# A change to a kernel

A Trainium2 kernel in raw Bass. Each change is traced through the code before it is run; then its result is given, and at the end why.

## The inputs

From the reference program:

~~~python
kernel_name = 'mk_flamingo_gated_d2_seqx_r8_4d34d0'
~~~

The reference program's inputs, by name, type and shape:

~~~text
x: float32 [32, 128, 128]
ctx_1024: float32 [32, 77, 128]
mask_BxS2_bf1: bool [32, 77]
g_xattn: float32 [2]
g_ffn: float32 [2]
L0_xattn_W_q: float32 [16, 128, 8]
L0_xattn_W_k: float32 [16, 128, 8]
L0_xattn_W_v: float32 [16, 128, 8]
L0_xattn_W_o: float32 [128, 128]
L0_xattn_b_o: float32 [128]
L0_ffn_w1: float32 [512, 128]
L0_ffn_conv_w: float32 [512, 1, 3]
L0_ffn_conv_b: float32 [512]
L0_ffn_w2: float32 [128, 512]
L1_xattn_g_x: float32 [128]
L1_xattn_b_x: float32 [128]
L1_xattn_g_l: float32 [128]
L1_xattn_b_l: float32 [128]
L1_xattn_Wq: float32 [128, 1024]
L1_xattn_Wkv: float32 [128, 2048]
L1_xattn_Wout: float32 [1024, 128]
L1_xattn_g_o: float32 [128]
L1_xattn_b_o: float32 [128]
L1_ffn_Wg: float32 [8, 128]
L1_ffn_W1: float32 [8, 256, 128]
L1_ffn_W2: float32 [8, 256, 128]
L1_ffn_W3: float32 [8, 128, 256]
~~~

## The kernel

This version passes the check below. Parts that the changes do not touch are left out, as marked.

~~~python
import concourse.bass as bass
from concourse import mybir
from contextlib import ExitStack
FP32 = mybir.dt.float32
FP16 = mybir.dt.float16
INT32 = mybir.dt.int32
UINT32 = mybir.dt.uint32
UINT8 = mybir.dt.uint8
ALU = mybir.AluOpType
ACT = mybir.ActivationFunctionType
AX = mybir.AxisListType
B, S, D = 32, 128, 128
# ... lines 13 to 22 left out
T = 256
ROW = 2 * 128 + 16
# ... lines 25 to 28 left out
CH = 4
NCH = B // CH
# ... lines 31 to 34 left out
AS = 1024.0
# ... lines 36 to 41 left out
def rsqrt(dve, link, out, var, t1, t2):
    link(dve.tensor_scalar(t1, var, EPS, None, ALU.add))
    link(dve.tensor_single_scalar(t2.bitcast(INT32), t1.bitcast(INT32), 1, ALU.arith_shift_right))
    link(dve.tensor_scalar(out.bitcast(INT32), t2.bitcast(INT32), -1.0, float(0x5F3759DF), ALU.mult, ALU.add))
    for _ in range(3):
        link(dve.scalar_tensor_tensor(t2, out, -0.5, out, ALU.mult, ALU.mult))
        link(dve.tensor_tensor(t2, t2, t1, ALU.mult))
        link(dve.scalar_tensor_tensor(out, t2, 1.5, out, ALU.add, ALU.mult))
def row_statistics(dve, link, w, bn):
    for b in range(B):
        last = dve.bn_stats(bn[:, b], w.X[:, b])
    link(last)
    for b in range(B):
        last = dve.bn_aggr(w.mv[:, b], bn[:, b])
    link(last)
def linker(eng, sem, base=0):
    n = [0]
    def link(ins):
        n[0] += 1
        ins.then_inc(sem, 1)
        eng.wait_ge(sem, base + n[0])
    return link
class Memory:
# ... lines 65 to 72 left out
    def sem(self, name):
        if self.spent is None:
            return self.stack.enter_context(self.nc.semaphore(f"{self.tag}_{name}"))
        self.spent.append(self.nc.alloc_semaphore(f"{self.tag}_{name}"))
        return self.spent[-1]
    def block(self):
        return self.stack.enter_context(self.nc.Block())
def setup(nc, a, w, bank):
    with Memory(nc, "setup", w.spent) as m:
# ... lines 82 to 93 left out
        rows = m.sb("rows", [128, 3, D])
# ... lines 95 to 104 left out
        rows_in, blank_in, tile_i = m.sem("rows_in"), m.sem("blank_in"), m.sb("tile_i", [1, TILES], INT32)
        x_in = [m.sem(f"x_in{i}") for i in range(4)]
        ctx_in, l0_in, ffn_in, l1_in, moe_in, small_in = (
            m.sem(n) for n in ("ctx_in", "l0_in", "ffn_in", "l1_in", "moe_in", "small_in"))
        made, tanh_done, summed, quant_done, chain, tiles_done, hi_done, lo_done, plain_hi, mask_done, pchain = (
            m.sem(n) for n in ("made", "tanh_done", "summed", "quant_done", "chain", "tiles_done", "hi_done",
# ... lines 111 to 137 left out
        def tile_bank(k, src):
            p, t, n = src.shape
# ... lines 140 to 142 left out
        def product_heads(g):
            first = 2 * HG * (g // 2) + g % 2
            return slice(first, first + 2 * HG - 1, 2)
        @block.sync
        def _(sp):
# ... lines 148 to 150 left out
            for i, src in enumerate((a["w1"], a["w2"])):
                sp.dma_start(nat_moe[:, i], src.rearrange("e (m p) d -> p (e m) d", p=128)).then_inc(moe_in, 16)
# ... lines 153 to 162 left out
        def _(act):
# ... lines 164 to 171 left out
            for dst, src in ((nat_q0, a["q0"]), (nat_k0, a["k0"]), (nat_v0, a["v0"])):
                act.dma_start(dst[:].rearrange("d (h k) -> d h k", k=DK0), src.rearrange("h d k -> d h k")).then_inc(l0_in, 16)
# ... lines 174 to 176 left out
            for i, src in enumerate((a["bo0"], a["go1"], a["bo1"])):
                act.dma_start(rows[:, i], src.rearrange("(o n) -> o n", o=1).broadcast_to([128, D])).then_inc(small_in, 16)
            for i, src in enumerate((a["gl1"], a["bl1"], a["gx1"], a["bx1"])):
                act.dma_start(w.gb[:, i:i + 1], src.rearrange("(n o) -> n o", o=1)).then_inc(small_in, 16)
# ... lines 181 to 188 left out
            act.activation(comp[:, 0], nat_q0[:], ACT.Copy, scale=WS).then_inc(plain_hi, 1)
            act.activation(comp[:, 2], nat_k0[:], ACT.Copy, scale=WS).then_inc(plain_hi, 1)
            act.activation(w.v0h[:], nat_v0[:], ACT.Copy, scale=WS).then_inc(plain_hi, 1)
            for k, (src, _, hi, _, scale) in enumerate(tiles):
                if k == FIRST_L1:
                    act.wait_ge(l1_in, 80)
                    act.activation(w.v1h[:], nat_v1[:], ACT.Copy, scale=WS).then_inc(plain_hi, 1)
                    act.activation(w.o1h[:], nat_o1[:], ACT.Copy, scale=WS).then_inc(plain_hi, 1)
                act.wait_ge(tiles_done, k + 1)
                act.activation(hi, tile_bank(k, src), ACT.Copy, scale=scale).then_inc(hi_done, 1)
            for g in range(G):
                act.wait_ge(tiles_done, NT + g + 1)
                act.activation(w.ah[:, product_heads(g)], product_bank(g), ACT.Copy,
                               scale=AS * DK1 ** -0.5).then_inc(hi_done, 1)
        @block.tensor
        def _(pe):
# ... lines 205 to 207 left out
            for k, (src, stage, _, _, _) in enumerate(tiles):
                if stage == LD_L1:
                    pe.wait_ge(l1_in, 80)
                elif stage == LD_MOE:
                    pe.wait_ge(moe_in, 48)
                elif stage == LD_SMALL:
                    pe.wait_ge(small_in, 12 * 16)
                    pe.wait_ge(mask_done, 1)
                elif stage == TAPS:
                    pe.wait_ge(quant_done, 2)
                elif stage == QUANT:
# ... lines 219 to 223 left out
                p, t, n = src.shape
                dst = tile_bank(k, src)
                for i in range(t):
                    last = pe.transpose(dst[:, i, :], src[:, i, :], w.ident[0:p, 0:p])
                last.then_inc(tiles_done, 1)
            pe.wait_ge(hi_done, L1_TILES)
            for g in range(G):
                pe.wait_ge(hi_done, NT + g - NB + 1)
                pe.wait_ge(lo_done, lows(NT + g - NB + 1))
                for i in range(HG):
                    half, t = slice(DK1 * (g % 2), DK1 * (g % 2) + DK1), HG * (g // 2) + i
# ... lines 235 to 238 left out
        def _(pool):
# ... lines 240 to 264 left out
            pool.tensor_scalar(mask_f[:, 0], mask_f[:, 0], -1.0, -MASKED, ALU.add, ALU.mult).then_inc(mask_done, 1)
            pool.tensor_copy(w.mask01[:].rearrange("p b c -> p (b c)"), mask_rows[:]).then_inc(mask_done, 1)
        @block.vector
        def _(dve):
# ... lines 269 to 277 left out
            rsqrt(dve, link, w.rstd[:], w.mv[:, :, 1], t1[:], t2[:])
            dve.wait_ge(ffn_in, 64)
            link(dve.tensor_reduce(absum[:], nat_f[:], AX.X, ALU.add, apply_absolute_value=True))
            dve.sem_inc(summed, 1)
# ... lines 282 to 284 left out
            for i in (1, 0):
                link(dve.tensor_scalar(nat_f[:, i], nat_f[:, i], winv[:, i:i + 1], ROUND, ALU.mult, ALU.add))
                link(dve.tensor_scalar(nat_f[:, i], nat_f[:, i], ROUND, 1.0, ALU.subtract, ALU.min))
# ... lines 288 to 297 left out
            dve.sem_inc(quant_done, 1)
# ... lines 299 to 301 left out
            dve.tensor_scalar(w.bias0[:], rows[:, 0], tanhs[:, 0:1], None, ALU.mult)
            dve.tensor_scalar(w.gain1[:], rows[:, 1], tanhs[:, 1:2], None, ALU.mult)
            dve.tensor_scalar(w.bias1[:], rows[:, 2], tanhs[:, 1:2], None, ALU.mult)
# ... lines 305 to 314 left out
            link(dve.scalar_tensor_tensor(comp[:, 1], nat_q0[:], WS, comp[:, 0], ALU.mult, ALU.subtract))
            link(dve.scalar_tensor_tensor(comp[:, 3], nat_k0[:], WS, comp[:, 2], ALU.mult, ALU.subtract))
            dve.scalar_tensor_tensor(w.v0l[:], nat_v0[:], WS, w.v0h[:], ALU.mult, ALU.subtract)
# ... lines 318 to 320 left out
                    dve.tensor_copy(dst[:, i], heads[:, i].unsqueeze(2).broadcast_to([128, G, PARTS, DK0]))
            for k, (src, _, hi, lo, scale) in enumerate(tiles):
                if k == FIRST_L1:
                    dve.wait_ge(plain_hi, 5)
                    dve.wait_ge(l1_in, 80)
                    dve.scalar_tensor_tensor(w.v1l[:], nat_v1[:], WS, w.v1h[:], ALU.mult, ALU.subtract)
                    dve.scalar_tensor_tensor(w.o1l[:].rearrange("p t d -> p (t d)"), nat_o1[:].rearrange("p t d -> p (t d)"), WS,
                                             w.o1h[:].rearrange("p t d -> p (t d)"), ALU.mult, ALU.subtract)
                if lo is not None:
                    dve.wait_ge(hi_done, k + 1)
                    dve.scalar_tensor_tensor(lo, tile_bank(k, src), scale, hi, ALU.mult, ALU.subtract).then_inc(lo_done, 1)
            for g in range(G):
                dve.wait_ge(hi_done, NT + g + 1)
                dve.scalar_tensor_tensor(w.al[:, product_heads(g)], product_bank(g), AS * DK1 ** -0.5,
                                         w.ah[:, product_heads(g)], ALU.mult, ALU.subtract).then_inc(lo_done, 1)
class Split:
    def __init__(self, name, rows, src, hi, lo, by=None, mean=None, rstd=None, shift=None, gain=None, bias=None, depth=2):
        self.name, self.rows, self.src, self.hi, self.lo = name, rows, src, hi, lo
        self.by, self.mean, self.rstd, self.shift, self.gain, self.bias = by, mean, rstd, shift, gain, bias
        self.depth = depth
def split_transposed(nc, w, bank, tag, jobs, before=None, after=None):
    with Memory(nc, tag, w.spent) as m:
        for at, job in enumerate(jobs):
            n, rows = job.name, job.rows
# ... lines 345 to 351 stand in the diff
        def chunks(eng, job, body):
            if job.by == "vector" and job.depth == 2:
                with eng.Fori(0, NCH // 4) as i:
                    for n in range(4):
                        body(i * 4 + n, n % 2)
            else:
                for k in range(NCH):
                    body(k, k % job.depth)
        def normalise(eng, job, k, u):
# ... lines 361 to 371 stand in the diff
            if pre is not None:
                pre(dve, linker(dve, chain))
            for job in jobs:
                if job.by == "vector":
                    chunks(dve, job, lambda k, u: normalise(dve, job, k, u))
            if post is not None:
                post(dve, linker(dve, chain))
# ... lines 379 to 399 stand in the diff
                        if job.gain is None:
                            last = act.activation(dst, job.banks[u], ACT.Copy)
                        else:
# ... lines 403 to 422 stand in the diff
        q_high, k_high = m.sb("q_high", [128, 2, CH, S], FP16), m.sb("k_high", [128, 2, CH, C], FP16)
        q_done, q_hi, q_lo, k_done, k_hi, k_lo, v_done, v_hi, v_out, biased = (
            m.sem(n) for n in ("q_done", "q_hi", "q_lo", "k_done", "k_hi", "k_lo", "v_done", "v_hi", "v_out", "biased"))
        block = m.block()
        KC = CH * C
        q_bank = [bank[i][:, :] for i in range(HG)]
        k_bank = [bank[4 + i % 2][:, 0:KC] for i in range(HG)]
        v_bank = [bank[6 + u][0:C, :] for u in range(2)]
        @block.tensor
        def _(pe):
            pe.sem_inc(q_lo, HG)
            pe.sem_inc(k_lo, 2)
            pe.sem_inc(v_out, 2)
            with pe.Fori(0, NCH // 2) as i:
                for u in range(2):
                    chunk = bass.ds(i * (2 * CH) + CH * u, CH)
                    for g in range(HG):
                        n = HG * u + g
                        pe.wait_ge(q_lo, i * (2 * HG) + (n + 1))
                        for k, (wt, x) in enumerate(((w.q0h, xh), (w.q0l, xh), (w.q0h, xl))):
                            last = pe.matmul(q_bank[g], wt[:, g].rearrange("p j r d -> p (j r d)"), x[:, chunk, :],
                                             start=k == 0, stop=k == 2)
                        last.then_inc(q_done, 1)
# ... lines 446 to 451 left out
                    for c in range(CH):
                        one = bass.ds(i * (2 * CH) + (CH * u + c), 1)
                        for k, (x, wt) in enumerate(((ch, w.v0h), (ch, w.v0l), (cl, w.v0h))):
                            last = pe.matmul(v_bank[u][:, D * c:D * c + D], x[:, one, :], wt[:], start=k == 0, stop=k == 2)
                    last.then_inc(v_done, 1)
        @block.scalar
        def _(act):
            with act.Fori(0, NCH // 2) as i:
                for u in range(2):
                    for g in range(HG):
# ... lines 462 to 464 left out
                        act.activation(q_high[:, g % 2], q_bank[g].rearrange("p (c s) -> p c s", c=CH), ACT.Copy,
                                       scale=w.low_q[:]).then_inc(q_hi, 1)
                        act.wait_ge(k_done, i * (2 * HG) + (n + 1))
                        act.wait_ge(k_lo, i * (2 * HG) + (n + 1))
                        act.activation(k_high[:, g % 2], k_bank[g].rearrange("p (c s) -> p c s", c=CH), ACT.Copy,
                                       scale=w.low_k[:]).then_inc(k_hi, 1)
                    act.wait_ge(v_done, i * 2 + (u + 1))
                    for c in range(CH):
                        one = bass.ds(i * (2 * CH) + (CH * u + c), 1)
                        head = v_bank[u][:, D * c:D * c + D].rearrange("p (o h k) -> p o h k", o=1, k=DK0)
                        last = act.activation(vals[:, one, :, 0, 0:DK0], head, ACT.Copy, scale=1.0 / WS)
                    last.then_inc(v_hi, 1)
        @block.vector
        def _(dve):
            for i, value in enumerate((1.0, 0.0)):
                dve.memset(vals[:, :, :, i, DK0:DK0 + 1], value)
            with dve.Fori(0, NCH // 2) as i:
                for u in range(2):
                    chunk = bass.ds(i * (2 * CH) + CH * u, CH)
                    for g in range(HG):
                        n = HG * u + g
                        dve.wait_ge(q_hi, i * (2 * HG) + (n + 1))
                        dve.scalar_tensor_tensor(qst[:, g, chunk, :], q_bank[g].rearrange("p (c s) -> p c s", c=CH), SQ,
                                                 q_high[:, g % 2], ALU.mult, ALU.subtract).then_inc(q_lo, 1)
                        dve.wait_ge(k_hi, i * (2 * HG) + (n + 1))
                        dve.scalar_tensor_tensor(kst[:, g, chunk, :], k_bank[g].rearrange("p (c s) -> p c s", c=CH),
                                                 1.0 / WS, k_high[:, g % 2], ALU.mult, ALU.subtract).then_inc(k_lo, 1)
                    dve.wait_ge(v_hi, i * 2 + (u + 1))
                    for c in range(CH):
                        one = bass.ds(i * (2 * CH) + (CH * u + c), 1)
                        head = v_bank[u][:, D * c:D * c + D].rearrange("p (o h k) -> p o h k", o=1, k=DK0)
                        last = dve.scalar_tensor_tensor(vals[:, one, :, 1, 0:DK0], head, 1.0 / WS, vals[:, one, :, 0, 0:DK0],
                                                        ALU.mult, ALU.subtract)
                    last.then_inc(v_out, 1)
        @block.gpsimd
        def _(pool):
            for k in range(NCH):
                rows = w.X[:, CH * k:CH * k + CH, :]
                pool.tensor_tensor(rows, rows, w.bias0[:].unsqueeze(1).broadcast_to([S, CH, D]), ALU.add).then_inc(biased, 1)
def attention0(nc, w, bank, qst, kst, vals):
    with Memory(nc, "attention0") as m:
# ... lines 506 to 515 left out
        (scored, maxed, shifted, exped, p_split, mixed, totalled, inverted, normed, heads_hi, heads_lo, projected, added,
         bn_done) = (
            m.sem(n) for n in ("scored", "maxed", "shifted", "exped", "p_split", "mixed", "totalled", "inverted", "normed",
                               "heads_hi", "heads_lo", "projected", "added", "bn_done"))
        turned_in = [m.sem(f"turned_in{u}") for u in range(2)]
# ... lines 521 to 527 left out
        def rows(n):
            j = n % G
            return slice(32 * j, 32 * j + 32)
        @block.gpsimd
        def _(pool):
            for n in range(B * G):
# ... lines 534 to 536 left out
                pool.tensor_tensor(probs_l[:, n % SLOTS], probs[:, n % 2], probs_h[:, n % SLOTS], ALU.subtract).then_inc(p_split, 1)
# ... lines 538 to 547 left out
        def _(pe):
            def scores(pair):
                if pair:
                    pe.wait_ge(maxed, 2 * pair)
                for i in range(HG):
                    for n in units(pair):
                        ins = pe.matmul(score[n % 2][:, i], qst[rows(n), i, n // G, :], kst[rows(n), i, n // G, :],
# ... lines 555 to 557 left out
            def scores_by_key(pair):
# ... lines 559 to 561 left out
                for i in range(HG):
                    for n in units(pair):
                        pe.matmul(score_t[n % 4][:, i], kst[rows(n), i, n // G, :], qst[rows(n), i, n // G, :],
# ... lines 565 to 603 left out
        def _(act):
# ... lines 605 to 612 left out
            def heads_high(b):
                act.wait_ge(normed, b + 1)
# ... lines 615 to 624 left out
        def _(dve):
# ... lines 626 to 628 left out
            def normalise(b):
                dve.wait_ge(mixed, (b + 1) * G)
                dve.tensor_reduce(summed[:], mix.rearrange("p h i k -> p h k i"), AX.X, ALU.add).then_inc(totalled, 1)
                dve.wait_ge(totalled, b + 1)
                dve.reciprocal(recip[:], summed[:, :, DK0]).then_inc(inverted, 1)
                dve.wait_ge(inverted, b + 1)
                dve.tensor_tensor(heads_out[:, b % 2], summed[:, :, 0:DK0], recip[:].unsqueeze(2).broadcast_to([S, H, DK0]),
                                  ALU.mult).then_inc(normed, 1)
            def heads_low(b):
# ... lines 638 to 640 left out
                dve.tensor_tensor(heads_l[:, b % 2], heads_out[:, b % 2].rearrange("p h k -> p (h k)"), heads_h[:, b % 2],
                                  ALU.subtract).then_inc(heads_lo, 1)
            def residual(b):
                dve.wait_ge(projected, b + 1)
                dve.scalar_tensor_tensor(w.X[:, b, :], out_p, w.tg0[:], w.X[:, b, :], ALU.mult, ALU.add).then_inc(added, 1)
# ... lines 646 to 653 left out
            for pair in range(PAIRS):
# ... lines 655 to 662 left out
                if first and b >= 2:
                    normalise(b - 2)
# ... lines 665 to 668 left out
            for b in range(B - 2, B):
                normalise(b)
# ... lines 671 to 675 left out
def feed_forward0(nc, w, bank):
    with Memory(nc, "feed_forward0") as m:
        normed, rounded = m.sb("normed", [S, 2, CH, D]), m.sb("rounded", [S, 2, CH, D])
        amax, scale, step_of = m.sb("amax", [S, 2, CH]), m.sb("scale", [S, 2, CH]), m.sb("step_of", [S, 2, CH])
# ... lines 680 to 686 left out
        (rsqrt_done, normed_in, scales, rounded_in, quant, turned, rows_hi, rows_lo, conved, activated, silued, returned,
         scale_in, biased_in, whole_in, projected, added, chain, achain, out_scale_in) = (
            m.sem(n) for n in ("rsqrt_done", "normed_in", "scales", "rounded_in", "quant", "turned", "rows_hi", "rows_lo",
                               "conved", "activated", "silued", "returned", "scale_in", "biased_in",
                               "whole_in", "projected", "added", "chain", "achain", "out_scale_in"))
        turned_in = [m.sem(f"turned_in{c}") for c in range(CH)]
# ... lines 693 to 697 left out
        def chunks(body):
            for k in range(NCH):
                body(k, k % 2)
        def within(k, ahead):
            return not isinstance(k, int) or k + ahead < NCH
# ... lines 703 to 708 left out
        def _(pool):
            def quantise(k, u):
                pool.wait_ge(scales, k + 1)
                for c in range(CH):
                    last = pool.tensor_scalar(rounded[:, u, c], normed[:, u, c], scale[:, u, c:c + 1], ROUND, ALU.mult, ALU.add)
                last.then_inc(rounded_in, 1)
                pool.wait_ge(rounded_in, k + 1)
                if not isinstance(k, int) or k >= 2:
                    pool.wait_ge(turned, k - 1)
                for c in range(CH):
                    last = pool.tensor_scalar(normed[:, u, c], rounded[:, u, c], -ROUND, step_of[:, u, c:c + 1],
                                              ALU.add, ALU.mult)
                last.then_inc(quant, 1)
            def unbias(k, c):
# ... lines 723 to 725 left out
                pool.tensor_scalar(whole[:, c], biased[:, c % 2], ROUND, None, ALU.subtract).then_inc(whole_in, 1)
# ... lines 727 to 746 left out
        def _(pe):
            def turn(k, u):
# ... lines 749 to 751 left out
                for c in range(CH):
                    last = pe.transpose(rows_t[:, c, :], normed[:, u, c], w.ident[:])
                last.then_inc(turned, 1)
            def convolve(k, u, t):
# ... lines 756 to 760 left out
                for i, (tap, wt, x) in enumerate(products):
                    to = slice(max(0, 1 - tap), S - max(0, tap - 1))
                    of = slice(max(0, tap - 1), S - max(0, 1 - tap))
                    last = pe.matmul(conv[t % 2][:, :, to], wt[:, tap, t], x[:, u, :, of], start=i == 0, stop=i == len(products) - 1)
# ... lines 765 to 801 left out
            project(B - 2, CH - 2, NCH - 1)
            project(B - 1, CH - 1, NCH - 1)
        @block.scalar
        def _(act):
            def rows_high(k, u):
                act.wait_ge(turned, k + 1)
# ... lines 808 to 810 left out
            def activate(k, t):
# ... lines 812 to 815 left out
                src = bank[1 + t % 2][:, :]
                act.activation(tanh[:, t % 2], src, ACT.Tanh, bias=w.conv_b_half[:, t:t + 1], scale=0.5 / WS)
                act.activation(pre[:, t % 2], src, ACT.Identity, bias=w.conv_b[:, t:t + 1], scale=1.0 / WS).then_inc(activated, 1)
            def quantise(k, c):
# ... lines 820 to 824 left out
                act.activation(biased[:, c % 2], bank[3 + c % 2][:, :], ACT.Copy, bias=ROUND,
                               scale=scale2[:, c % 2:c % 2 + 1]).then_inc(biased_in, 1)
# ... lines 827 to 841 left out
        def _(dve):
            LINKS = 2
            OUT_LINKS = 2
            def normalise(k, u, half):
                if half == 0 and late(k, 2):
                    dve.wait_ge(turned, k - 1)
                for c in range(2 * half, 2 * half + 2):
                    one = slice(k * CH + c, k * CH + c + 1)
                    last = dve.tensor_scalar(normed[:, u, c:c + 1], w.X[:, one, :], w.mv[:, one, 0:1], w.rstd[:, one],
                                             ALU.subtract, ALU.mult)
                last.then_inc(normed_in, 1)
            def scales_of(k, u):
                dve.wait_ge(normed_in, 2 * k + 2)
                dve.tensor_reduce(amax[:, u], normed[:, u], AX.X, ALU.max, apply_absolute_value=True).then_inc(chain, 1)
# ... lines 856 to 860 left out
                dve.reciprocal(scale[:, u], step_of[:, u]).then_inc(scales, 1)
            def rows_low(k, u):
                dve.wait_ge(rows_hi, k + 1)
                dve.tensor_tensor(rows_l[:, u], rows_t, rows_h[:, u], ALU.subtract).then_inc(rows_lo, 1)
            def multiply(k, u, t):
                dve.wait_ge(activated, k * M0 + (t + 1))
                dve.scalar_tensor_tensor(silu[:, u, t], tanh[:, t % 2], 1.0, pre[:, t % 2], ALU.add, ALU.mult).then_inc(silued, 1)
# ... lines 868 to 878 left out
            def residual(n, c):
# ... lines 880 to 882 left out
                dve.scalar_tensor_tensor(row, out_p.unsqueeze(1), out_of[:, c:c + 1], row, ALU.mult, ALU.add).then_inc(added, 1)
            def body(k, u):
                for c in range(CH):
                    there, n, at, _ = behind(k, c, 3)
                    if there:
                        residual(n, at)
# ... lines 889 to 897 left out
                    if c < 2 and within(k, 3):
                        normalise(k + 3, 1 - u, c)
                    if c == 2 and within(k, 3):
                        scales_of(k + 3, 1 - u)
            rsqrt(dve, linker(dve, rsqrt_done), w.rstd[:], w.mv[:, :, 1], t1[:], t2[:])
            for k in range(3):
# ... lines 904 to 906 left out
                for half in range(2):
                    normalise(k, k % 2, half)
# ... lines 909 to 916 left out
def mask_keys(w, kv, jobs):
    def memory(m):
        diff = m.sb("diff", [D, 2, B // 2, C], FP16)
        steps = m.sem("steps")
        def work(dve, link):
            for job in jobs:
                dve.wait_ge(job.high, NCH + job.depth)
            halves = [slice(0, B // 2), slice(B // 2, B)]
            latent0 = [kv[:, x, 0, 0:1].broadcast_to([D, B // 2, C]) for x in halves]
            for i, x in enumerate(halves):
                dve.tensor_tensor(diff[:, i], kv[:, x, 0, S:KV], latent0[i], ALU.subtract).then_inc(steps, 1)
# ... lines 928 to 932 left out
            for i, x in enumerate(halves):
                dve.wait_ge(steps, i + 3)
                dve.tensor_tensor(kv[:, x, 2, S:KV], diff[:, i], latent0[i], ALU.add)
        return work
    return memory
def latent_scale(w):
    def memory(m):
        t1, t2, v = (m.sb(n, [S, B]) for n in ("t1", "t2", "v"))
        bn = m.sb("bn", [S, B, 6])
        def work(dve, link):
            row_statistics(dve, link, w, bn)
            link(dve.tensor_scalar(v[:], w.mv[:, :, 1], 1.0 + EPS, EPS * EPS - EPS, ALU.mult, ALU.add))
            rsqrt(dve, link, w.rstd[:], v[:], t1[:], t2[:])
        return work
    return memory
def context_scale(w):
    def memory(m):
        t1, t2, bn, mv = m.sb("t1", [C, B]), m.sb("t2", [C, B]), m.sb("bn", [C, B, 6]), m.sb("mv", [C, B, 2])
        def work(dve, link):
# ... lines 952 to 957 left out
            rsqrt(dve, link, w.rstd_c[:], mv[:, :, 1], t1[:], t2[:])
            dve.scalar_tensor_tensor(w.shift_c[:], mv[:, :, 0], -1.0, w.rstd_c[:], ALU.mult, ALU.mult)
# ... lines 960 to 964 left out
def attention1(m, w, bank, kv):
# ... lines 966 to 980 left out
    rstd, shift, part, power = m.sb("rstd", [S, 2, BATCH]), m.sb("shift", [S, 2, BATCH]), m.sb("part", [S, BATCH]), m.sb("power", [S, BATCH])
# ... lines 982 to 992 left out
    (xchain, pchain, out_scaled, x_scaled, rows_in, gated, topped, indexed, compared, diffed, gexped, onced, inverted, selected, ranked,
     rank_read, multiplied, placed, tallied, counted_up, pay_hi, pay_lo, numbered, padded, counted, rows_turned, rows_hi, rows_lo) = (
        m.sem(n) for n in ("xchain", "pchain", "out_scaled", "x_scaled", "rows_in", "gated", "topped", "indexed", "compared", "diffed",
# ... lines 996 to 999 left out
    turned_x = [m.sem(f"turned_x{u}") for u in range(2)]
    (ones_in, t_done, t_hi, t_lo, scored, maxed, shifted, exped_l, exped_c, p_split, v_done, v_hi, v_out, mixed, normed, heads_hi,
     heads_lo, projected, out_copied, out_read, out_normed, scaled, summed, x_read, biased, nchain, chain) = (
        m.sem(n) for n in ("ones_in", "t_done", "t_hi", "t_lo", "scored", "maxed", "shifted", "exped_l", "exped_c",
                           "p_split", "v_done", "v_hi", "v_out", "mixed", "normed", "heads_hi", "heads_lo", "projected",
                           "out_copied", "out_read", "out_normed", "scaled", "summed", "x_read", "biased", "nchain", "chain"))
    turned_in = [m.sem(f"turned_in{u}") for u in range(2)]
# ... lines 1007 to 1018 left out
    LAT, CTX = slice(0, S), slice(S, KV)
# ... lines 1020 to 1032 left out
    def batch(k):
        return slice(BATCH * k, BATCH * k + BATCH)
    def gpsimd(pool):
        def probs_low(b, g):
            if late(b * G + g, 2):
                pool.wait_ge(mixed, b * G + (g - 1))
            for exped, low, whole, high in ((exped_l, pl_l, probs_l, ph_l), (exped_c, pl_c, probs_c, ph_c)):
                pool.wait_ge(exped, b * G + (g + 1))
                last = pool.tensor_tensor(low[:, g % 2], whole[:, g % 2], high[:, g % 2], ALU.subtract)
            last.then_inc(p_split, 1)
        def add_bias(k):
            rows = w.X[:, batch(k), :]
            pool.tensor_tensor(rows, rows, w.bias1[:].unsqueeze(1).broadcast_to([S, BATCH, D]), ALU.add).then_inc(biased, 1)
        def gain(k):
            pool.wait_ge(out_normed, k + 1)
            pool.tensor_tensor(zn[:], zn[:], w.gain1[:].unsqueeze(1).broadcast_to([S, BATCH, D]), ALU.mult).then_inc(scaled, 1)
        def residual(k):
            rows = w.X[:, batch(k), :]
            pool.wait_ge(scaled, k + 1)
            pool.wait_ge(biased, k + 1)
            pool.tensor_tensor(rows, zn[:], rows, ALU.add).then_inc(summed, 1)
        def heads_low(t, half):
# ... lines 1055 to 1058 left out
            pool.tensor_tensor(heads_l[:, t % 2, half], whole, heads_h[:, t % 2, half], ALU.subtract).then_inc(heads_lo, 1)
# ... lines 1060 to 1084 left out
        def rows_low(k):
            u = k % 2
            pool.wait_ge(pay_hi, k + 1)
            pool.tensor_tensor(pay[:, u, 0, :, D:2 * D], normed_x, pay[:, u, 0, :, 0:D], ALU.subtract).then_inc(pay_lo, 1)
        def differ(k):
# ... lines 1090 to 1092 left out
            pool.tensor_tensor(diff[:], top[:, :, 1], top[:, :, 0], ALU.subtract).then_inc(diffed, 1)
        def select(k):
# ... lines 1095 to 1097 left out
            pool.tensor_tensor(sel[:, k % 2], is_it[:, 0], is_it[:, 1], ALU.add).then_inc(selected, 1)
# ... lines 1099 to 1101 left out
        def count_up(k):
# ... lines 1103 to 1106 left out
            else:
                pool.wait_ge(counted_up, k)
                pool.tensor_tensor(so_far[:], so_far[:], tally[:], ALU.add).then_inc(counted_up, 1)
# ... lines 1110 to 1185 left out
    def sync(sp):
# ... lines 1187 to 1193 left out
        def rows(k):
# ... lines 1195 to 1218 left out
    def tensor(pe):
# ... lines 1220 to 1251 left out
        def mix_values(b, g, u):
            pe.wait_ge(p_split, b * G + (g + 1))
            pe.wait_ge(v_out, b * G + (g + 1))
            if late(b * G + g):
                pe.wait_ge(normed, b * G + g)
# ... lines 1257 to 1367 left out
    def scalar(act):
        def t_high(b, g, u):
            act.wait_ge(t_done, b * G + (g + 1))
            act.activation(th[:, g], t_bank, ACT.Copy, scale=1.0 / AS).then_inc(t_hi, 1)
        def exp(b, g, u):
# ... lines 1373 to 1381 left out
            for dst in (probs_c, ph_c):
                last = act.activation(dst[:, g % 2], by_key_c, ACT.Exp, bias=w.mask_bias[:, 0, b:b + 1])
            last.then_inc(exped_c, 1)
        def values_out(b, g, u):
# ... lines 1386 to 1388 left out
            for dst, src in ((vh_l, v_l), (vh_c, v_c)):
                last = act.activation(dst[:, u, HG * g:HG * g + HG, 0:DK1], src.rearrange("p (h k) -> p h k", k=DK1),
                                      ACT.Copy, scale=1.0 / WS)
            last.then_inc(v_hi, 1)
        def heads_high(t, half):
            whole = heads_out[:, t % 2, 8 * half:8 * half + 8].rearrange("p h k -> p (h k)")
            act.wait_ge(normed, G * t + 2 * half + 2)
# ... lines 1396 to 1403 left out
        def out_norm(k):
# ... lines 1405 to 1407 left out
            for t in range(BATCH * k, BATCH * k + BATCH):
                i = t % BATCH
                last = act.activation(zn[:, i], out[:, t % (2 * BATCH)], ACT.Identity, bias=shift[:, 0, i:i + 1],
                                      scale=rstd[:, 0, i:i + 1])
# ... lines 1412 to 1415 left out
        def normalise_x(k):
# ... lines 1417 to 1419 left out
            for i in range(BATCH):
                last = act.activation(normed_x[:, i], w.X[:, BATCH * k + i], ACT.Identity, bias=shift[:, 1, i:i + 1],
                                      scale=rstd[:, 1, i:i + 1])
# ... lines 1423 to 1435 left out
        def gate_exp(k):
            act.wait_ge(diffed, k + 1)
            act.activation(expd[:], diff[:], ACT.Exp, scale=1.0 / WS).then_inc(gexped, 1)
        def one_more(k):
            act.wait_ge(gexped, k + 1)
            act.activation(w.share[:, batch(k), 1], expd[:], ACT.Copy, bias=1.0).then_inc(onced, 1)
        def other_share(k):
            act.wait_ge(inverted, k + 1)
            act.activation(w.share[:, batch(k), 1], w.share[:, batch(k), 0], ACT.Copy, bias=1.0, scale=-1.0).then_inc(w.shared, 1)
# ... lines 1445 to 1497 left out
    def vector(dve):
        def t_low(b, g, u):
            dve.wait_ge(t_hi, b * G + (g + 1))
            dve.scalar_tensor_tensor(tl[:, g].rearrange("p h s -> p (h s)"), bank[0][:, :], 1.0 / AS,
                                     th[:, g].rearrange("p h s -> p (h s)"), ALU.mult, ALU.subtract).then_inc(t_lo, 1)
# ... lines 1503 to 1507 left out
        def values_low(b, g, u):
            dve.wait_ge(v_hi, b * G + (g + 1))
            for dst, high, src in ((vl_l, vh_l, v_l), (vl_c, vh_c, v_c)):
                cols = slice(HG * g, HG * g + HG)
                last = dve.scalar_tensor_tensor(dst[:, u, cols, 0:DK1], src.rearrange("p (h k) -> p h k", k=DK1), 1.0 / WS,
                                                high[:, u, cols, 0:DK1], ALU.mult, ALU.subtract)
            last.then_inc(v_out, 1)
        def normalise(b, g, u):
            dve.wait_ge(mixed, b * G + (g + 1))
            dve.reciprocal(recip[:], mix[:, :, DK1]).then_inc(nchain, 1)
            dve.wait_ge(nchain, b * G + (g + 1))
            if late(b, 2) and g == 0:
                dve.wait_ge(heads_lo, (b - 1) * 2)
            dve.tensor_tensor(heads_out[:, u, HG * g:HG * g + HG], mix[:, :, 0:DK1],
                              recip[:].unsqueeze(2).broadcast_to([S, HG, DK1]), ALU.mult).then_inc(normed, 1)
# ... lines 1523 to 1563 left out
        def find(k):
            dve.wait_ge(ranked, k + 1)
            dve.tensor_tensor(spot[:], rank, w.region[:].unsqueeze(1).broadcast_to([S, BATCH, E]), ALU.add).then_inc(rank_read, 1)
        def places(k):
            dve.wait_ge(multiplied, k + 1)
            dve.tensor_reduce(place[:], at_it[:], AX.X, ALU.add).then_inc(placed, 1)
        def tallies(k):
# ... lines 1571 to 1573 left out
            dve.tensor_reduce(tally[:], sel[:, k % 2].rearrange("p c e -> p e c"), AX.X, ALU.add).then_inc(tallied, 1)
        def heads_low(t, half):
# ... lines 1576 to 1579 left out
            dve.tensor_tensor(heads_l[:, t % 2, half], whole, heads_h[:, t % 2, half], ALU.subtract).then_inc(heads_lo, 1)
        def rows_low(k):
            u = k % 2
            dve.wait_ge(pay_hi, k + 1)
            dve.tensor_tensor(pay[:, u, 0, :, D:2 * D], normed_x, pay[:, u, 0, :, 0:D], ALU.subtract).then_inc(pay_lo, 1)
# ... lines 1585 to 1588 left out
        def residuals(k):
            def one(t):
                i = t % BATCH
                dve.wait_ge(scaled, k + i + 1)
                dve.tensor_tensor(w.X[:, t], zn[:, i], w.X[:, t], ALU.add).then_inc(summed, 1)
            dve.wait_ge(biased, k + 1)
            for t in range(BATCH * k, BATCH * k + BATCH):
# ... lines 1596 to 1598 left out
                if i:
                    one(t - 1)
            one(BATCH * k + BATCH - 1)
        def select(k):
            dve.wait_ge(compared, k + 1)
            dve.wait_ge(ranked, k - 1)
            dve.tensor_tensor(sel[:, k % 2], is_it[:, 0], is_it[:, 1], ALU.add).then_inc(selected, 1)
# ... lines 1606 to 1608 left out
        def count_up(k):
# ... lines 1610 to 1612 left out
            dve.tensor_tensor(so_far[:], so_far[:], tally[:], ALU.add).then_inc(counted_up, 1)
# ... lines 1614 to 1616 left out
        def body(b):
            for g in range(G):
# ... lines 1619 to 1621 left out
                if g == 0 and n:
                    normalise(*unit(n - 1))
                if n + 2 < UNITS:
                    t_low(*unit(n + 2))
                if g > 0:
                    normalise(*unit(n - 1))
# ... lines 1628 to 1670 left out
        def tail():
            rows_low(SIX)
            normalise(*unit(UNITS - 1))
# ... lines 1674 to 1693 left out
        link(dve.tensor_scalar(blocks[:], count[0:1], float(T - 1), None, ALU.add))
# ... lines 1695 to 1698 left out
        link(dve.tensor_reduce(upto[:], pairs[:], AX.X, ALU.add))
        link(dve.tensor_tensor(past[:], w.tile_iota[:].unsqueeze(2).broadcast_to([1, TILES, E]),
                               upto[:].unsqueeze(1).broadcast_to([1, TILES, E]), ALU.is_ge))
        link(dve.tensor_reduce(expert[:], past[:], AX.X, ALU.add))
        link(dve.tensor_tensor(past[:], past[:], blocks[:].unsqueeze(1).broadcast_to([1, TILES, E]), ALU.mult))
        link(dve.tensor_reduce(before_it[:], past[:], AX.X, ALU.add))
        link(dve.tensor_tensor(before_it[:], w.tile_iota[:], before_it[:], ALU.subtract))
        link(dve.tensor_scalar(before_it[:], before_it[:], float(T), None, ALU.mult))
        link(dve.scalar_tensor_tensor(before_it[:], expert[:], float(B * S), before_it[:], ALU.mult, ALU.add))
# ... lines 1708 to 1712 left out
def experts(m, a, w, bank, keys):
    LAG = 3
    RX, RY, RB = len(w.rows_in), len(w.y_out), len(w.both_in)
    RH, RW = 3, 4
    at = [0]
    def within_keys(count, length, dt=FP32):
        size = count * length * (1 if dt == FP16 else 2)
        view = keys[:, at[0]:at[0] + size]
        at[0] += size
        return (view if dt == FP16 else view.bitcast(FP32)).rearrange("p (n k) -> p n k", n=count)
    rows = within_keys(RX, T // S * ROW, FP16).rearrange("p n (r c) -> p n r c", c=ROW)
# ... lines 1724 to 1729 left out
    both = w.ctx[:].rearrange("p (n c i) d -> p n c i d", n=RB, i=2)
    (turned, x_ready, h_done, tanhed, halved, hid_in, hid_hi, hid_lo, y_done, y_copied, summed, finished) = (
        m.sem(n) for n in ("turned", "x_ready", "h_done", "tanhed", "halved", "hid_in", "hid_hi", "hid_lo", "y_done", "y_copied", "summed",
# ... lines 1733 to 1741 left out
    def sync(sp):
# ... lines 1743 to 1745 left out
        for n in range(TILES):
            row = sp.value_load(w.table[0:1, 0, n:n + 1], min_val=0, max_val=ROWS - T)
            if n >= RX:
                sp.wait_ge(turned, n - RX + 1)
                sp.wait_ge(y_out[(n - RX) % RY], SENDS * ((n - RX) // RY + 1))
            sp.dma_start(rows[:, n % RX], w.tokens[bass.ds(row, T), :].rearrange("(p r) c -> p r c", p=S)).then_inc(rows_in[n % RX], 16)
# ... lines 1752 to 1754 left out
        for k in range(NCH):
            if k >= RB:
                sp.wait_ge(finished, k - RB + 1)
            sp.dma_start(both[:, k % RB], back[:, CH * k:CH * k + CH]).then_inc(both_in[k % RB], 16)
    def tensor(pe):
        def turn(n):
# ... lines 1761 to 1763 left out
            for i in range(2):
                for r in range(T // S):
                    last = pe.matmul(by_channel[n % 2][:, i, S * r:S * r + S], rows[:, n % RX, r, D * i:D * i + D], w.identh[:],
                                     start=True, stop=True)
            last.then_inc(turned, 1)
# ... lines 1769 to 1781 left out
        def fall(n):
# ... lines 1783 to 1786 left out
            for r in range(T // S):
                rows = slice(S * r, S * r + S)
                for j in range(MH):
                    wh, wl = (x[:, bass.ds(first + j, 1), :].rearrange("p o d -> p (o d)") for x in (w.w3h, w.w3l))
                    for k, (x, wt) in enumerate(((hidden_h, wh), (hidden_h, wl), (hidden_l, wh))):
                        last = pe.matmul(y[n % 2][:, r], x[:, n % RW, j, rows], wt, start=j == 0 and k == 0,
# ... lines 1793 to 1807 left out
    def scalar(act):
        def channels(n):
            act.wait_ge(turned, n + 1)
# ... lines 1811 to 1813 left out
        def squash(n):
# ... lines 1815 to 1817 left out
            act.activation(tanh[:, n % 2], h1[n % 2], ACT.Tanh, scale=0.5 / WS).then_inc(tanhed, 1)
# ... lines 1819 to 1823 left out
        def copy_out(n):
# ... lines 1825 to 1827 left out
            act.activation(y_rows[:, n % RY], y[n % 2], ACT.Copy, scale=w.moe_out[:]).then_inc(y_copied, 1)
# ... lines 1829 to 1839 left out
        for k in range(NCH):
            rows = slice(CH * k, CH * k + CH)
            act.wait_ge(finished, k + 1)
            act.dma_start(a["out"].rearrange("b s d -> s b d")[:, rows], w.X[:, rows]).then_inc(stored, 16)
        act.wait_ge(stored, 16 * NCH)
    def vector(dve):
        def halve(n):
# ... lines 1847 to 1849 left out
            dve.scalar_tensor_tensor(half[:, n % 2], tanh[:, n % 2], 1.0, h1[n % 2], ALU.add, ALU.mult).then_inc(halved, 1)
# ... lines 1851 to 1856 left out
        def hidden_low(n):
            dve.wait_ge(hid_hi, n + 1)
            dve.tensor_tensor(hidden_l[:, n % RW], hidden[:, n % RH], hidden_h[:, n % RW], ALU.subtract).then_inc(hid_lo, 1)
        def combine(k):
            dve.wait_ge(both_in[k % RB], 16 * (k // RB + 1))
            for i in range(2):
                for c in range(CH):
                    b = CH * k + c
                    last = dve.scalar_tensor_tensor(w.X[:, b], both[:, k % RB, c, i], w.share[:, b, i:i + 1], w.X[:, b],
                                                    ALU.mult, ALU.add)
# ... lines 1867 to 1877 left out
        for k in range(NCH):
            combine(k)
    def gpsimd(pool):
        def send(n):
            pool.wait_ge(y_copied, n + 1)
            pool.wait_ge(rows_in[n % RX], 16 * (n // RX + 1))
            for r in range(T // S):
                pool.indirect_dma_start(w.outputs, bass.IndirectOffsetOnAxis(ap=rows[:, n % RX, r, 2 * D:2 * D + 2].bitcast(UINT32), axis=0),
# ... lines 1886 to 1890 left out
def second_half(nc, a, w, bank, kv, keys):
    with Memory(nc, "attention1", w.spent) as m, Memory(nc, "experts", w.spent) as n:
        attending, choosing = attention1(m, w, bank, kv), experts(n, a, w, bank, keys)
        block = n.block()
        @block.gpsimd
        def _(pool):
            attending.gpsimd(pool)
            choosing.gpsimd(pool)
        @block.sync
        def _(sp):
            attending.sync(sp)
            choosing.sync(sp)
        @block.tensor
        def _(pe):
            attending.tensor(pe)
            choosing.tensor(pe)
        @block.scalar
        def _(act):
            attending.scalar(act)
            choosing.scalar(act)
        @block.vector
        def _(dve):
            attending.vector(dve)
            choosing.vector(dve)
def flamingo(nc, a):
    with ExitStack() as stack:
# ... lines 1917 to 1920 left out
        bank = [stack.enter_context(nc.psum_tensor(f"bank{i}", [128, 512], FP32)) for i in range(8)]
        w.X = sb("X", [S, B, D])
        w.mv, w.rstd = sb("mv", [S, B, 2]), sb("rstd", [S, B])
        w.rstd_c, w.shift_c = sb("rstd_c", [C, B]), sb("shift_c", [C, B])
# ... lines 1925 to 1949 left out
        w.outputs = nc.dram_tensor("outputs", (2 * B * S, D), FP32).ap()
        def sems(name, count):
            return [stack.enter_context(nc.semaphore(f"{name}{i}")) for i in range(count)]
        w.cleared, w.stored, w.tabled, w.shared = (sems(name, 1)[0] for name in ("cleared", "stored", "tabled", "shared"))
        w.sent, w.doubled, w.rows_in, w.y_out, w.both_in = (
            sems(name, count) for name, count in (("sent", 2), ("doubled", 2), ("rows_in", 13), ("y_out", 6), ("both_in", 4)))
        with ExitStack() as ctx_stack:
            w.ctx = ctx_stack.enter_context(nc.sbuf_tensor("ctx", [S, B, D], FP32))
            setup(nc, a, w, bank)
            with Memory(nc, "layer0") as m:
                qst, kst = m.sb("qst", [128, HG, B, S], FP16), m.sb("kst", [128, HG, B, C], FP16)
                vals = m.sb("vals", [C, B, H, 2, DK0 + 1], FP16)
                with Memory(nc, "rows0") as rows:
                    xh, xl = rows.sb("xh", [D, B, S], FP16), rows.sb("xl", [D, B, S], FP16)
                    ch, cl = rows.sb("ch", [D, B, C], FP16), rows.sb("cl", [D, B, C], FP16)
                    split_transposed(nc, w, bank, "split0", [
                        Split("x", S, w.X, lambda c: xh[:, c, :], lambda c: xl[:, c, :], "vector", w.mv, w.rstd),
                        Split("ctx", C, w.ctx[0:C], lambda c: ch[:, c, :], lambda c: cl[:, c, :])], after=context_scale(w))
                    project0(nc, w, bank, xh, xl, ch, cl, qst, kst, vals)
                attention0(nc, w, bank, qst, kst, vals)
            feed_forward0(nc, w, bank)
            with Memory(nc, "layer1") as m:
                keys = m.sb("kv", [D, B * 3 * KV], FP16)
# ... lines 1973 to 1979 stand in the diff
                nc.clear_and_free_semaphores(w.spent)
                nc.all_engine_barrier()
                w.spent = []
                second_half(nc, a, w, bank, kv, keys)
_INS = {'x': 'x', 'ctx': 'ctx_1024', 'mask': 'mask_BxS2_bf1', 'gx': 'g_xattn', 'gf': 'g_ffn',
        'q0': 'L0_xattn_W_q', 'k0': 'L0_xattn_W_k', 'v0': 'L0_xattn_W_v', 'o0': 'L0_xattn_W_o', 'bo0': 'L0_xattn_b_o',
        'fw1': 'L0_ffn_w1', 'cw': 'L0_ffn_conv_w', 'cb': 'L0_ffn_conv_b', 'fw2': 'L0_ffn_w2',
        'gx1': 'L1_xattn_g_x', 'bx1': 'L1_xattn_b_x', 'gl1': 'L1_xattn_g_l', 'bl1': 'L1_xattn_b_l',
        'q1': 'L1_xattn_Wq', 'kv1': 'L1_xattn_Wkv', 'o1': 'L1_xattn_Wout', 'go1': 'L1_xattn_g_o', 'bo1': 'L1_xattn_b_o',
        'wg': 'L1_ffn_Wg', 'w1': 'L1_ffn_W1', 'w2': 'L1_ffn_W2', 'w3': 'L1_ffn_W3'}
def kernel(**inputs):
    import numpy as _np
    import concourse.bacc as _bacc
    from concourse import mybir as _mybir
    from concourse.bass_utils import run_bass_kernel_spmd as _run
    nc = _bacc.Bacc("TRN2", target_bir_lowering=False, num_devices=1)
    arrays, aps = {}, {}
    for short, name in _INS.items():
        v = _np.ascontiguousarray(inputs[name])
        if v.dtype == _np.bool_:
            v = v.view(_np.uint8)
        arrays[f"in_{short}"] = v
        aps[short] = nc.dram_tensor(f"in_{short}", v.shape, _mybir.dt.from_np(v.dtype), kind="ExternalInput").ap()
# ... lines 2003 to 2006 left out
~~~

## The check

Each version is built for the chip and then run in the instruction-level simulator with its race detector on. The run must end, and the outputs must be finite and agree with the reference within bounds. A version can fail by a data race, a semaphore race, a deadlock, NaN or inf, wrong values, a read of memory that it has not written, or a refusal by the build. The simulator fills memory that was never written with NaN and refuses most reads of bytes that still belong to an earlier tile.

## Change 1, to the kernel above

~~~diff
--- before.py
+++ after.py
@@ -345,7 +345,8 @@
             job.normed = m.sb(f"normed_{n}", [rows, job.depth, CH, D]) if job.by else None
             job.whole = m.sb(f"whole_{n}", [128, job.depth, CH, rows])
             job.ready, job.turned, job.high, job.split = (m.sem(f"{x}_{n}") for x in ("ready", "turned", "high", "split"))
-            job.banks = [bank[2 * at + u][:, 0:CH * rows].rearrange("p (c r) -> p c r", r=rows) for u in range(job.depth)]
+            of = [0, 1, 6, 7] if job.by == "both" else [2 * at + u for u in range(job.depth)]
+            job.banks = [bank[i][:, 0:CH * rows].rearrange("p (c r) -> p c r", r=rows) for i in of]
         chain = m.sem("chain")
         pre, post = (work(m) if work is not None else None for work in (before, after))
         block = m.block()
@@ -361,11 +362,8 @@
             eng.wait_ge(job.turned, k + 1)
             for c in range(CH):
                 one = slice(k * CH + c, k * CH + c + 1) if isinstance(k, int) else bass.ds(k * CH + c, 1)
-                if job.by == "gpsimd":
-                    how = (job.rstd[:, one], job.shift[:, one], ALU.mult, ALU.add)
-                else:
-                    how = (job.mean[:, one, 0:1], job.rstd[:, one], ALU.subtract, ALU.mult)
-                last = eng.tensor_scalar(job.normed[:, u, c:c + 1], job.src[:, one, :], *how)
+                last = eng.tensor_scalar(job.normed[:, u, c:c + 1], job.src[:, one, :], job.mean[:, one, 0:1], job.rstd[:, one],
+                                         ALU.subtract, ALU.mult)
             last.then_inc(job.ready, 1)
         @block.vector
         def _(dve):
@@ -379,21 +377,34 @@
         @block.tensor
         def _(pe):
             for job in jobs:
+                pe.sem_inc(job.turned, job.depth)
+            for job in jobs:
                 def turn(k, u):
-                    if job.by:
+                    if job.by == "both":
+                        pe.wait_ge(job.ready, 2 * (k + 1))
+                    elif job.by:
                         pe.wait_ge(job.ready, k + 1)
                     pe.wait_ge(job.high, k + 1)
                     for c in range(CH):
                         rows = job.normed[:, u, c] if job.by else job.src[:, k * CH + c]
                         last = pe.transpose(job.banks[u][:, c, :], rows, w.ident[0:job.rows, 0:job.rows])
                     last.then_inc(job.turned, 1)
-                pe.sem_inc(job.turned, job.depth)
                 chunks(pe, job, turn)
         @block.scalar
         def _(act):
+            def second_half(job, k):
+                u = k % job.depth
+                act.wait_ge(job.turned, k + 1)
+                for c in range(CH // 2, CH):
+                    one = slice(k * CH + c, k * CH + c + 1)
+                    last = act.activation(job.normed[:, u, c], job.src[:, k * CH + c], ACT.Identity, bias=job.shift[:, one],
+                                          scale=job.rstd[:, one])
+                last.then_inc(job.ready, 1)
             for job in jobs:
                 def copy(k, u):
                     chunk = bass.ds(k * CH, CH)
+                    if job.by == "both" and k + 2 < NCH:
+                        second_half(job, k + 2)
                     act.wait_ge(job.turned, k + job.depth + 1)
                     act.wait_ge(job.split, k + 1)
                     for dst in (job.whole[:, u], job.hi(chunk)):
@@ -403,20 +414,31 @@
                             last = act.activation(dst, job.banks[u], ACT.Identity, bias=job.bias, scale=job.gain)
                     last.then_inc(job.high, 1)
                 act.sem_inc(job.high, job.depth)
+                if job.by == "both":
+                    second_half(job, 0)
+                    second_half(job, 1)
                 chunks(act, job, copy)
         @block.gpsimd
         def _(pool):
+            def first_half(job, k):
+                u = k % job.depth
+                pool.wait_ge(job.turned, k + 1)
+                for c in range(CH // 2):
+                    one = slice(k * CH + c, k * CH + c + 1)
+                    last = pool.tensor_scalar(job.normed[:, u, c:c + 1], job.src[:, one, :], job.rstd[:, one], job.shift[:, one],
+                                              ALU.mult, ALU.add)
+                last.then_inc(job.ready, 1)
             for job in jobs:
                 def low(k, u):
                     chunk = bass.ds(k * CH, CH)
+                    if job.by == "both" and k + 3 < NCH:
+                        first_half(job, k + 3)
                     pool.wait_ge(job.high, k + job.depth + 1)
                     pool.tensor_tensor(job.lo(chunk), job.whole[:, u], job.hi(chunk), ALU.subtract).then_inc(job.split, 1)
-                    if job.by == "gpsimd" and k + 2 < NCH:
-                        normalise(pool, job, k + 2, u)
                 pool.sem_inc(job.split, job.depth)
-                if job.by == "gpsimd":
-                    normalise(pool, job, 0, 0)
-                    normalise(pool, job, 1, 1)
+                if job.by == "both":
+                    for k in range(3):
+                        first_half(job, k)
                 chunks(pool, job, low)
 def project0(nc, w, bank, xh, xl, ch, cl, qst, kst, vals):
     with Memory(nc, "project0") as m:
@@ -1973,7 +1995,7 @@
                 kv = keys[:].rearrange("p (b i k) -> p b i k", i=3, k=KV)
                 gain_l, bias_l, gain_x, bias_x = (w.gb[:, i:i + 1] for i in range(4))
                 jobs = [Split("ctx", C, w.ctx[0:C], lambda c: kv[:, c, 0, S:KV], lambda c: kv[:, c, 1, S:KV],
-                              "gpsimd", rstd=w.rstd_c, shift=w.shift_c, gain=gain_x, bias=bias_x),
+                              "both", rstd=w.rstd_c, shift=w.shift_c, gain=gain_x, bias=bias_x, depth=4),
                         Split("x", S, w.X, lambda c: kv[:, c, 0, 0:S], lambda c: kv[:, c, 1, 0:S],
                               "vector", w.mv, w.rstd, gain=gain_l, bias=bias_l, depth=4)]
                 split_transposed(nc, w, bank, "split1", jobs, before=latent_scale(w), after=mask_keys(w, kv, jobs))
~~~

### Trace

1. The diff, hunk by hunk.
   - Hunk 1: `job.banks` now comes from a list `of`. It is banks 0, 1, 6, 7 for a job whose `by` is "both", otherwise `2 * at + u`.
   - Hunk 2: `normalise` loses its "gpsimd" form and keeps mean and rstd with subtract and mult.
   - Hunk 3 (tensor): `pe.sem_inc(job.turned, job.depth)` moves ahead of all jobs, and the wait for "both" becomes `pe.wait_ge(job.ready, 2 * (k + 1))`.
   - Hunk 3 (scalar): a new `second_half` writes `job.normed[:, u, 2:4]` and increments `job.ready`; `copy` calls it for k + 2.
   - Hunk 4: act calls `second_half` for chunks 0 and 1 up front. Pool gets `first_half`, which writes `job.normed[:, u, 0:2]` and increments `job.ready`; it runs for chunks 0, 1, 2 up front and for k + 3 inside `low`.
   - Hunk 5: the ctx job of split1 becomes "both" with depth 4.

2. Banks. In split1, ctx has at = 0, by = "both", depth 4, so `of` = [0, 1, 6, 7]. Job x has at = 1, depth 4, so `of` = [2, 3, 4, 5]. The eight banks are disjoint. In split0, x gets 0, 1 and ctx (by None, depth 2) gets 2, 3, as before. The list is as long as `job.depth` in each case. One bank holds `CH * rows` columns, at most 4 * 128 = 512 fp32, which is 2 KiB. This closes on the numbers.

3. Slots of `normed` for ctx. `u = k % job.depth` gives 0 1 2 3 0 1 2 3 for the NCH = 8 chunks. `chunks` takes its else branch, because by is not "vector", so k is a Python int and the body receives `k % 4`. Producers and consumer agree on the slot. Reuse: chunk 4 writes slot 0 after `wait_ge(job.turned, 5)`. `turned` starts at 4 through `pe.sem_inc`, so 5 means that turn(0) has completed, its increment being attached to the transpose. Chunk 7 needs 8, hence turn(3). The write-after-read on `normed` is closed by that wait.

4. The moved `sem_inc` on `turned`. Could giving x its 4 credits early let the vector engine do harm? Vector then runs `normalise` for x chunks 0..3 before ctx is finished. It writes only `normed_x` slots 0..3, which nothing has read, after `pre` made `w.rstd` on the same queue with linked waits. Chunk 4 needs turned_x = 5, a real turn. PE alone increments each `turned`. No fault here.

5. Operands. `pool.tensor_scalar` takes SBUF tiles `normed`, `src`, `rstd` and `shift`; none is in PSUM. `act.activation(..., ACT.Identity, bias=job.shift[:, one], scale=job.rstd[:, one])` has [C, 1] per-partition pointers, a form the Trainium skill gives for ScalarE. The formula rstd * x + shift matches pool's mult then add. `w.rstd_c` and `w.shift_c` were written in split0's `context_scale`, an earlier block. Legal.

6. Semaphore `ready` for ctx. Two engines now increment it, once per chunk each:
   pool: `last.then_inc(job.ready, 1)` in `first_half`,
   act: `last.then_inc(job.ready, 1)` in `second_half`.
   PE waits `pe.wait_ge(job.ready, 2 * (k + 1))`. Does a count of 2 prove that both halves of chunk 0 exist?

7. First trip, by hand. `turned` = 4 after the `sem_inc`. Pool's `first_half(0)`, `(1)`, `(2)` wait for turned 1, 2, 3, all met at once. Pool can therefore raise `ready` to 3 with no help from act. Act's `second_half(0)` and `(1)` wait for 1 and 2, also met, so act can raise it to 2 with no help from pool. PE's turn(0) waits for 2. That is met by {pool 0, act 0}, by {pool 0, pool 1}, or by {act 0, act 1}. In the second case PE reads `normed[:, 0, 2]` and `normed[:, 0, 3]` while act may still be writing them; in the third it reads columns 0 and 1 before pool has finished.

8. Is there another wait that orders pool against act before chunk 0? Between the block start and those calls, act runs `act.sem_inc(job.high, 4)` and pool runs `pool.sem_inc(job.split, 4)`; neither waits on the other. PE's other wait, `pe.wait_ge(job.high, k + 1)`, is 1 against the initial 4. Nothing closes it. The Trainium skill's page on the architecture states that engines run in parallel and synchronize only through semaphores, so no order exists by position.

9. Middle trip, k = 3. Turn(3) waits for ready 8. Pool's chunk 4 comes inside low(1), before low(1)'s own high wait; it waits for turned 5, which turn(0) supplies. Pool may thus have contributed 5 while act has contributed 3 (chunks 0, 1, 2), total 8, and act's half of chunk 3 is still missing. The ambiguity therefore persists beyond the start. Last trip, k = 7, needs 16, the full total of 8 + 8, and that one is exact.

10. Deadlock question. copy(k) calls `second_half(k + 2)`, needing turned k + 3, that is turn(k - 2), already required by copy(k - 2). low(k) calls `first_half(k + 3)`, needing turn(k - 1). turn(k - 1) needs ready 2k from chunks at most k - 1, produced earlier on both queues, plus high k. No cycle appears. `mask_keys` waits `NCH + job.depth` = 12, which equals 4 + 8 increments of `high`.

11. Space. `normed_ctx` goes from 2 to 4 slots of 4 * 128 * 4 bytes, adding 4 KiB, and `whole_ctx` adds 2 slots of 4 * C * 4 bytes. The total cannot be formed from the printed lines.

12. Weighing. Banks, slot reuse, operands and progress hold. `ready` does not: the wait for 2(k + 1) counts increments from two unordered engines, and for chunks before the last, different sets of increments can meet it. The structure is ambiguous on every schedule. The stale read of a half-written `normed` slot follows only on some schedules and is the consequence. The forecast is that the race detector refuses the wait on `ready_ctx` as a semaphore race, with a data race on `normed_ctx` as the second reading.

Verdict before the run: it fails with a semaphore race (chance of passing: 4 in 100).

### Result

The version failed with a semaphore race.

~~~text
SemaphoreRace: PE (I-9103) waits for semaphore $213 split1_ready_ctx >= 2, which can be met by Activation (I-9203) (incremented it to 1), Pool (I-9295) (incremented it to 2) and also by Pool (I-9295) (incremented it to 2), Pool (I-9298) (incremented it to 3), Pool (I-9301) (incremented it to 5), Pool (I-9304) (incremented it to 7): on hardware the wait may pass after either.
~~~

## Trying a fix

Step 7 found it: `split1_ready_ctx >= 2` is met by Activation I-9203 plus Pool I-9295, or by increments of Pool alone, such as I-9295 and I-9298. Each producer needs its own count, so `second_half` gets a separate semaphore and PE waits for both at `k + 1`.

~~~diff
--- before.py
+++ after.py
@@ -346,4 +346,5 @@
             job.whole = m.sb(f"whole_{n}", [128, job.depth, CH, rows])
             job.ready, job.turned, job.high, job.split = (m.sem(f"{x}_{n}") for x in ("ready", "turned", "high", "split"))
+            job.ready_second = m.sem(f"ready_second_{n}") if job.by == "both" else None
             of = [0, 1, 6, 7] if job.by == "both" else [2 * at + u for u in range(job.depth)]
             job.banks = [bank[i][:, 0:CH * rows].rearrange("p (c r) -> p c r", r=rows) for i in of]
@@ -382,5 +383,6 @@
                 def turn(k, u):
                     if job.by == "both":
-                        pe.wait_ge(job.ready, 2 * (k + 1))
+                        pe.wait_ge(job.ready, k + 1)
+                        pe.wait_ge(job.ready_second, k + 1)
                     elif job.by:
                         pe.wait_ge(job.ready, k + 1)
@@ -400,5 +402,5 @@
                     last = act.activation(job.normed[:, u, c], job.src[:, k * CH + c], ACT.Identity, bias=job.shift[:, one],
                                           scale=job.rstd[:, one])
-                last.then_inc(job.ready, 1)
+                last.then_inc(job.ready_second, 1)
             for job in jobs:
                 def copy(k, u):
~~~

Each count now has one producer that works through its chunks in order, so `k + 1` on both proves that columns 0 to 3 of slot `u` are written. Eight chunks bring each count to 8, and progress follows step 10. One more semaphore is needed, only in split1, where the failing number was 213 of the 256 on the core, of which some are reserved. SBUF is unchanged. The remaining risk is a later fault that the stopped run hid, and it looks small. Chance of passing: 90 in 100.

The patched version passed the check.

The run confirms that the patched version passes this check, though it was not run on a chip. The patch cures the fault: PE now needs chunk k from each engine. It keeps the split of the work and the depth of 4, and costs one semaphore. Job x needs no such mending, since the vector engine alone increments its `ready`. The hunks of the change were not tested alone.

## Why change 1 failed

Where every increment is 1, as here, an increment that a wait does not count is safe only when ordered after the wait or after the increments that it counts; for the wait `split1_ready_ctx >= 2`, Pool's I-9298, I-9301 and I-9304 were ordered after neither. Before the change Pool alone raised ctx's `ready`, against `k + 1`. A chip would be exposed too: the message says "on hardware the wait may pass after either". Whether a chip then gives wrong values was not tried.

The trace in hindsight. The forecast of the trace was right. Steps 7 and 8 decided it. Step 7 holds, though it counts only the up-front calls: `low(0)` also runs `first_half(3)` before its `high` wait and needs only `turned` 4, so Pool alone reaches 4. Likewise act alone reaches 3, since `copy(0)` runs `second_half(2)` first. Step 9's 5 + 3 = 8 recounts correctly, and 16 is exact for the last chunk. The patched version's pass bears out banks, slot reuse, operands, progress and the space left open in step 11, in this check.

To carry over. When a change splits one producer's work between two engines, check whether a wait on a shared count can be met by one engine running ahead into later chunks; here, slot credits allowed it, and one semaphore per producer removed it.
